# A change to a kernel

A Trainium2 kernel in raw Bass. Each change is traced through the code before it is run; then its result is given, and at the end why.

## The kernel

This version passes the check below. Parts that the changes do not touch are left out, as marked.

~~~python
import math
from contextlib import ExitStack
import concourse.bass as bass
from concourse import mybir
F32 = mybir.dt.float32
F16 = mybir.dt.float16
F32R = mybir.dt.float32r
I32 = mybir.dt.int32
ALU = mybir.AluOpType
ACT = mybir.ActivationFunctionType
AX_X = mybir.AxisListType.X
P = 128
# ... lines 13 to 16 left out
class Steps:
    def __init__(self, eng, sem, before):
        self.eng, self.sem, self.before, self.n = eng, sem, before, 0
    def __call__(self, ins):
        self.n += 1
        ins.then_inc(self.sem, 1)
        self.eng.wait_ge(self.sem, self.before + self.n)
def changed(n):
    return max(1, int(n * SPARSITY / 2))
def macaron_kernel(nc, x_in, Wqkv, bqkv, Wout, bout, proj, W1, b1, W2, b2, gamma, beta, Wr, br, out):
    B, S, C = x_in.shape
    H, D, M = proj.shape
    FF = W1.shape[1]
    E = Wr.shape[1]
    G = B * S // P
    SUB = 4
    T = SUB * P
    NT = G // SUB
    NSEQ = T // S
    FC = FF // P
    K2 = 2 * FC
    PAIRS = H // 2
    HG = 4
    GROUPS = H // HG
    SETS = GROUPS // 2
    COPIES = P // (HG * D)
# ... lines 43 to 49 left out
    with ExitStack() as ctx:
        def sb(name, shape, dt=F32):
            return ctx.enter_context(nc.sbuf_tensor(name, shape, dt))
        def bank(name):
            return ctx.enter_context(nc.psum_tensor(name, [P, 512], F32))
        def sem(name):
            return ctx.enter_context(nc.semaphore(name))
# ... lines 57 to 60 left out
        w2 = [sb("w2_clean", [P, FC, P]), sb("w2_perturbed", [P, FC, P])]
        b1c = [sb("b1_clean", [P, FC]), sb("b1_perturbed", [P, FC])]
        b2c = [sb("b2_clean", [P, 1]), sb("b2_perturbed", [P, 1])]
# ... lines 64 to 80 left out
        w1h = [sb("w1h_clean", [P, FC, P], F32R), sb("w1h_perturbed", [P, FC, P], F32R)]
        w1l = [sb("w1l_clean", [P, FC, P], F32R), sb("w1l_perturbed", [P, FC, P], F32R)]
# ... lines 83 to 87 left out
        ab1 = sb("abs_b1", [P, FC])
        ab2 = sb("abs_b2", [P, 1])
        b_scaled = sb("b_scaled", [P, FC])
# ... lines 91 to 99 left out
        n_less = sb("n_less", [P, FC + 1])
        n_more = sb("n_more", [P, FC + 1])
# ... lines 102 to 105 left out
        eps_tile = sb("eps_tile", [P, SUB])
        spare = sb("spare", [P, 1])
        gelu_warm = sb("gelu_warm", [P, 1])
# ... lines 109 to 111 left out
        zeros = sb("zeros", [P, SUB])
# ... lines 113 to 116 left out
        xnTh = sb("xnTh", [P, T], F32R)
        xnTl = sb("xnTl", [P, T], F32R)
# ... lines 119 to 134 left out
        hid, yT = qf, kf[0:2]
        with ExitStack() as first_ffn:
            xnT_all = first_ffn.enter_context(nc.sbuf_tensor("xnT_all", [P, NT, T], F32))
            ytok_all = first_ffn.enter_context(nc.sbuf_tensor("ytok_all", [P, NT, SUB, C], F32))
            def fsb(name, shape, dt=F32):
                return first_ffn.enter_context(nc.sbuf_tensor(name, shape, dt))
            z_all = fsb("z_all", [P, G, E])
            zmax_all = fsb("zmax_all", [P, G])
            ez_all = fsb("ez_all", [P, G, E])
            rstd2_all = fsb("rstd2_all", [P, G])
# ... lines 145 to 148 left out
            with ExitStack() as search:
                def ssb(name, shape, dt=F32):
                    return search.enter_context(nc.sbuf_tensor(name, shape, dt))
                below = [ssb(f"below{g}", [P, 2, FF], F16) for g in range(2)]
                compared = ssb("compared", [P, 2, 2, FF], F16)
                ab1_row = ssb("abs_b1_row", [P, FF])
                ab2_row = ssb("abs_b2_row", [P, C])
                mag_w1 = ssb("abs_w1", [P, FF])
                scaled_w1 = ssb("scaled_w1", [P, FF])
                proj_copies = ssb("proj_copies", [P, H * M], F32R)
# ... lines 159 to 171 stand in the diff
        qk_stack = sb("qk_stack", [P, 2, GROUPS, T], F32R)
        aw = [sb(f"aw{i}", [P, NSEQ, 2, 2, AW]) for i in range(2)]
        ctxT = [sb(f"ctxT{i}", [P, T]) for i in range(2)]
        ctxv = sb("ctxv", [P, T])
        den = sb("den", [P, T])
# ... lines 177 to 181 left out
        bk = [bank(f"bank{i}") for i in range(8)]
        X_BANK = bk[7]
# ... lines 184 to 187 left out
        Y_BANK = [bk[3], bk[4]]
        YTOK_BANK = bk[5]
        L_BANK = bk[6]
        DIAG_BANK = [[bk[2], bk[3]], [bk[0], bk[1]]]
        CROSS_BANK = [bk[4], bk[5]]
# ... lines 193 to 199 stand in the diff
        w_loaded = sem("w_loaded")
        cols_loaded = sem("cols_loaded")
        late_loaded = sem("late_loaded")
# ... lines 203 to 226 left out
        weights_ready = sem("weights_ready")
# ... lines 228 to 240 left out
        feat_w_ready = sem("feat_w_ready")
        proj_placed = sem("proj_placed")
        b_ready = sem("b_ready")
# ... lines 244 to 255 stand in the diff
        logT_ready = sem("logT_ready")
        z_psum = sem("z_psum")
        z_step = sem("z_step")
        z_ready = sem("z_ready")
        z_raw_ready = sem("z_raw_ready")
        z_all_step = sem("z_all_step")
# ... lines 262 to 264 left out
        again_step = sem("again_step")
        xnT_split_again = sem("xnT_split_again")
        bias_step = sem("bias_step")
# ... lines 268 to 271 left out
        hid_psum = sem("hid_psum")
        hid_ready = sem("hid_ready")
        hid_used = sem("hid_used")
        y_ready = sem("y_ready")
        ytok_psum = sem("ytok_psum")
        y_added = sem("y_added")
        qk_psum = sem("qk_psum")
        qk_high_ready = sem("qk_high_ready")
        qk_low_ready = sem("qk_low_ready")
        stacked = [sem(f"stacked{g}") for g in range(GROUPS)]
        feat_psum = sem("feat_psum")
        feat_ready = sem("feat_ready")
        key_ready = sem("key_ready")
        shift_step = sem("shift_step")
        shift_ready = sem("shift_ready")
        v_psum = sem("v_psum")
        v_ready = sem("v_ready")
# ... lines 289 to 382 left out
        def _(act):
# ... lines 384 to 395 left out
            def ffn_body(t, n, first=False, last=False):
                for k in range(K2):
# ... lines 398 to 403 left out
                    nc.scalar.activation(hid[k % 4][:, :], H_BANK[k % 3][:, :], ACT.Gelu_apprx_tanh,
                                         bias=b1c[e][:, c:c + 1]).then_inc(hid_ready, 1)
# ... lines 406 to 408 left out
                    if k == 2 and not first:
                        act.wait_ge(hid_used, K2 * t)
                        nc.scalar.activation(yT[1][:, :], Y_BANK[1][:, :], ACT.Identity,
                                             bias=b2c[1][:, 0:1]).then_inc(y_ready, 1)
                    if k == 6:
                        act.wait_ge(hid_used, K2 * t + FC)
                        nc.scalar.activation(yT[0][:, :], Y_BANK[0][:, :], ACT.Identity,
                                             bias=b2c[0][:, 0:1]).then_inc(y_ready, 1)
# ... lines 417 to 421 left out
                if last:
                    act.wait_ge(hid_used, K2 * (t + 1))
                    nc.scalar.activation(yT[1][:, :], Y_BANK[1][:, :], ACT.Identity,
                                         bias=b2c[1][:, 0:1]).then_inc(y_ready, 1)
# ... lines 426 to 431 left out
            def gelu(e, q, k):
                act.wait_ge(hid_psum, q + k + 1)
                if e == 1 or not isinstance(q, int):
                    act.wait_ge(hid_used, q + k - 3)
                nc.scalar.activation(hid[k][:, :], (PH_BANK[k] if e else H_BANK[k % 2])[:, :], ACT.Gelu_apprx_tanh,
                                     bias=b1c[e][:, k:k + 1]).then_inc(hid_ready, 1)
            def clean_body(t, first, last):
                if first:
                    cnt_copy(0, 1)
                gelu(0, FC * t, 0)
                gelu(0, FC * t, 1)
                if first:
                    act.wait_ge(setup_psum, 1)
                    nc.scalar.copy(wv_t[:, :].rearrange("p (y o c) -> p y o c", y=2, o=SETS),
                                   TOK_BANK[:, 0:P].rearrange("p (o y c) -> p y o c", y=2, o=SETS)).then_inc(setup_copied, 1)
                    nc.scalar.copy(wout_t[:, :], TOK_BANK[:, P:2 * P]).then_inc(setup_copied, 1)
                    qk_cols = TOK_BANK[:, 2 * P:4 * P].rearrange("p (a o) -> p a o", a=2)
                    nc.scalar.copy(wqk_h[:, :, :], qk_cols).then_inc(setup_copied, 1)
                    nc.scalar.copy(wqk_t[:, :, :], qk_cols).then_inc(setup_copied, 1)
                act.wait_ge(logT_psum, t + 1)
                nc.scalar.copy(logT[:, :], L_BANK[:, 0:P]).then_inc(logT_ready, 1)
                if not last:
                    cnt_copy(2 * t + 1, 0)
                if not first:
                    ytok_keep(t - 1)
                gelu(0, FC * t, 2)
                act.wait_ge(z_psum, t + 1)
                nc.scalar.copy(z_all[:, bass.ds(t * SUB, SUB), :],
                               L_BANK[:, P:2 * P].rearrange("p (g w) -> p g w", g=SUB)[:, :, 0:E]).then_inc(z_raw_ready, 1)
                if not last:
                    cnt_copy(2 * t + 1, 1)
                gelu(0, FC * t, 3)
                if not last:
                    cnt_copy(2 * t + 2, 0)
                    act.wait_ge(xnT_kept, t + 1)
                    act.wait_ge(xnT_psum, t + 2)
                    nc.scalar.copy(xnTh[:, :], X_BANK[:, :]).then_inc(xnTh_step, 1)
                    xnT_copy(t + 1)
# ... lines 470 to 490 stand in the diff
                if to_last == 1:
# ... lines 492 to 506 stand in the diff
                    act.wait_ge(feat_psum, 4 * (GROUPS * i + g) + 2 * (a + 1))
                    if y == 0 and not (first and g < 2):
                        act.wait_ge(cross_psum, 2 * (GROUPS * i + g - 1))
                    if first and g == 0 and a == 1:
                        act.wait_ge(ytok_psum, 2 * NT)
                    nc.scalar.activation(dst[2 * (g % 2) + y][:, :], src[y][:, :], ACT.Relu).then_inc(feat_ready, 1)
            def normalise(n, tile):
                act.wait_ge(shift_ready, n - NT - 1)
                act.wait_ge(xnT_psum, n)
                for g in range(SUB):
                    last = nc.scalar.activation(xn[:, g, :], x[:, bass.ds(tile * SUB + g, 1), :], ACT.Identity,
                                                bias=shift[:, g:g + 1], scale=rstd[:, g:g + 1])
                last.then_inc(xn_ready, 1)
# ... lines 520 to 526 left out
            def qk_high(i, a, src=X_BANK):
                act.wait_ge(qk_psum, 2 * i + a + 1)
                if not (isinstance(i, int) and i == 0):
                    for g in range(GROUPS):
                        act.wait_ge(stacked[g], 16 * COPIES * i)
                nc.scalar.activation(qk_part[0][:, a, :], src[:, :], ACT.Identity,
                                     bias=bqk_sb[:, a:a + 1]).then_inc(qk_high_ready, 1)
            def ctx_copy(i, o, first=False):
# ... lines 535 to 539 left out
                nc.scalar.activation(ctxT[o][:, :], C_BANK[:, :], ACT.Identity,
                                     bias=delta_col[:, 0:1]).then_inc(ctxT_ready, 1)
# ... lines 542 to 567 left out
            nc.scalar.copy(xnTh[:, :], X_BANK[:, :]).then_inc(xnTh_step, 1)
            xnT_copy(0)
            act.wait_ge(b_loaded, 16 * N_B)
            clean_body(0, True, False)
            with act.Fori(1, NT - 1) as i:
# ... lines 573 to 589 stand in the diff
            attn_body(1, 4, second=True)
            with act.Fori(2, NT - 2) as i:
                attn_body(i, (i + 3) % NT)
# ... lines 593 to 599 left out
        def _(pool):
            nc.gpsimd.memset(minus_half[:, :], -0.5).then_inc(const_step, 1)
            nc.gpsimd.memset(eps_tile[:, :], EPS).then_inc(const_step, 1)
# ... lines 603 to 650 left out
            def hid_low(u, k):
# ... lines 652 to 657 left out
                nc.gpsimd.tensor_tensor(hidl[k % 4], hid[k % 4][:, :], hidh[k % 4].bitcast(F32),
                                        ALU.subtract).then_inc(low_pool, 1)
# ... lines 660 to 670 left out
            def split_w2(e):
                nc.gpsimd.tensor_copy(w2h[e][:, :, :], w2[e][:, :, :]).then_inc(w2_rounded, 1)
                pool.wait_ge(w2_rounded, e + 1)
                nc.gpsimd.tensor_tensor(w2l[e][:, :, :], w2[e][:, :, :], w2h[e][:, :, :].bitcast(F32),
                                        ALU.subtract).then_inc(w2_split, 1)
            def bout_add(i):
                xt = x[:, bass.ds(i * SUB, SUB), :]
                nc.gpsimd.tensor_tensor(xt, xt, bout_rows[:, :].unsqueeze(1).to_broadcast([P, SUB, C]),
                                        ALU.add).then_inc(bout_added, 1)
            def rows_low(n, high, low):
                pool.wait_ge(xnT_ready, n + 1)
                pool.wait_ge(xnTh_step, n + 1)
                nc.gpsimd.tensor_tensor(low[:, :], xnT[:, :], high[:, :].bitcast(F32),
# ... lines 684 to 690 stand in the diff
                pool.wait_ge(den_step, SUB * (i + 1))
                if not first:
                    pool.wait_ge(attn_psum, i)
                nc.gpsimd.tensor_tensor(ctxnT[:, :], ctxv[:, :], rden[:, :], ALU.mult).then_inc(ctxn_ready, 1)
            def attn_body(i, first=False, second=False, before_last=False, last=False):
# ... lines 696 to 706 left out
            nc.gpsimd.tensor_copy(w1h[0][:, :, :], w1[0][:, :, :]).then_inc(w1h_ready, 1)
            rstd_pow(0)
            pool.wait_ge(w1h_ready, 1)
            nc.gpsimd.tensor_tensor(w1l[0][:, :, :], w1[0][:, :, :], w1h[0][:, :, :].bitcast(F32),
                                    ALU.subtract).then_inc(clean_ready, 1)
            def keep_xnT(t):
                pool.wait_ge(xnT_ready, t + 1)
                nc.gpsimd.tensor_copy(xnT_all[:, bass.ds(t, 1), :], xnT[:, :]).then_inc(xnT_kept, 1)
# ... lines 715 to 719 left out
            def clean_body(t):
                rstd_pow(t + 1)
                second_norm(t + 1, t + 1, rstd2_all[:, bass.ds((t + 1) * SUB, SUB)])
                clean_low(t + 1)
                keep_xnT(t + 1)
# ... lines 725 to 751 left out
            clean_body(8)
            pool.wait_ge(proj_rounded, 1)
            nc.gpsimd.tensor_tensor(proj_copies[:, :], proj_copies[:, :].bitcast(F32), proj_parts[:, :].bitcast(F32),
                                    ALU.subtract).then_inc(feat_w_ready, 1)
            clean_body(9)
# ... lines 757 to 768 stand in the diff
                step(nc.gpsimd.tensor_tensor(t_, t_, s_, ALU.add))
                step(nc.gpsimd.tensor_scalar(s_, clean[:, :], SCALE, None, ALU.mult))
# ... lines 771 to 814 stand in the diff
            attn_body(2)
            pool.wait_ge(weights_ready, 2)
            for e in range(2):
                split_w2(e)
            with pool.Fori(3, NT - 2) as i:
# ... lines 820 to 827 left out
        def _(dve):
# ... lines 829 to 847 left out
            def stats_part(g, tile):
                V.bn_stats(bn6[:, g, :], x[:, bass.ds(tile * SUB + g, 1), :]).then_inc(stats_step, 1)
# ... lines 850 to 854 left out
                last.then_inc(stats_ready, 1)
            def stats(n, tile):
# ... lines 857 to 870 stand in the diff
                                           ALU.bitwise_or))
                compare(g)
# ... lines 873 to 890 left out
            def normalise(n, tile):
                dve.wait_ge(rstd_ready, n + 1)
                for g in range(SUB):
                    last = normalise_part(g, tile)
                last.then_inc(xn_ready, 1)
            def split(high, low, src, step, count, split_ready):
                V.tensor_copy(high[:, :], src).then_inc(step, 1)
                dve.wait_ge(step, count)
                V.tensor_tensor(low[:, :], src, high[:, :].bitcast(F32), ALU.subtract).then_inc(split_ready, 1)
# ... lines 900 to 902 left out
            def add_expert(t, e, tile):
# ... lines 904 to 908 left out
                last.then_inc(y_added, 1)
            def probabilities(t, powers):
                dve.wait_ge(ez_ready, t - NT + 1)
                step = Steps(dve, prob_step, 4 * (t - NT))
                step(V.tensor_reduce(esum[:, :], powers[:, :, 1:E], AX_X, ALU.add))
                step(V.tensor_tensor(etot[:, :], esum[:, :], powers[:, :, 0], ALU.add))
                step(V.reciprocal(erec[:, :], etot[:, :]))
                V.scalar_tensor_tensor(out=prob[:, 0, :], in0=powers[:, :, 0], scalar=0.5, in1=erec[:, :],
# ... lines 917 to 923 stand in the diff
                propose(2 * t + 1, 0)
                stats_part(1, t + 1)
                test(2 * t + 1, 0)
# ... lines 927 to 932 stand in the diff
                dve.wait_ge(xnT_psum, t + 1)
                decide(2 * t + 2, 0)
                dve.wait_ge(rstd_ready, t + 2)
                normalise_part(0, t + 1)
                propose(2 * t + 2, 0)
                normalise_part(1, t + 1)
                test(2 * t + 2, 0)
                decide(2 * t + 2, 1)
                normalise_part(2, t + 1)
                propose(2 * t + 2, 1)
                normalise_part(3, t + 1).then_inc(xn_ready, 1)
                test(2 * t + 2, 1)
            def logits_shifted():
# ... lines 946 to 948 left out
                V.tensor_tensor(z_all[:, :, :], z_all[:, :, :], zmax_all[:, :].unsqueeze(2).to_broadcast([P, G, E]),
                                ALU.subtract).then_inc(z_all_ready, 1)
            def all_probabilities():
                dve.wait_ge(exp_ready, 1)
                step = Steps(dve, prob_all_ready, 0)
                step(V.tensor_reduce(esum_all[:, :], ez_all[:, :, 1:E], AX_X, ALU.add))
                step(V.tensor_tensor(etot_all[:, :], esum_all[:, :], ez_all[:, :, 0], ALU.add))
                step(V.reciprocal(erec_all[:, :], etot_all[:, :]))
                V.scalar_tensor_tensor(out=prob_all[:, 0, :], in0=ez_all[:, :, 0], scalar=0.5, in1=erec_all[:, :],
# ... lines 958 to 966 stand in the diff
                dve.wait_ge(y_added, 2 * t + 2)
                for g in range(SUB):
                    xt = x[:, bass.ds(t * SUB + g, 1), :]
                    last = V.scalar_tensor_tensor(out=xt, in0=PTOK_BANK[:, g * P:(g + 1) * P],
                                                  scalar=prob_all[:, 1, bass.ds(t * SUB + g, 1)], in1=xt, op0=ALU.mult,
                                                  op1=ALU.add)
                last.then_inc(y_added, 1)
            def add_clean(t):
                for g in range(SUB):
                    xt = x[:, bass.ds(t * SUB + g, 1), :]
                    done = V.scalar_tensor_tensor(out=xt, in0=ytok_all[:, bass.ds(t, 1), g, :],
# ... lines 978 to 1023 stand in the diff
            def hid_low(u, k):
                dve.wait_ge(hid_ready, K2 * (u + NT) + k + 1)
# ... lines 1026 to 1029 left out
                V.tensor_tensor(hidl[k % 4], hid[k % 4][:, :], hidh[k % 4].bitcast(F32),
                                ALU.subtract).then_inc(low_dve, 1)
            def ffn_body(u, following, odd, first=False, last=False):
# ... lines 1033 to 1044 left out
                V.tensor_tensor(z[:, :, :], z[:, :, :], zmax[:, :].unsqueeze(2).to_broadcast([P, SUB, E]),
                                ALU.subtract).then_inc(z_ready, 1)
# ... lines 1047 to 1109 left out
            def values(i, par, src=JOB_BANK):
                dve.wait_ge(v_psum, i + 1)
                rows = v_aug[par][:, :, :].rearrange("p s (y w) -> p (s y) w", y=2)[:, :, 0:2 * HG * VW]
                rows = rows.rearrange("p r (h w) -> p r h w", w=VW)[:, :, :, 0:2 * D:2]
                V.tensor_tensor(rows, src[:, :].rearrange("p (r h d) -> p r h d", h=2 * HG, d=D),
                                bv_wide[:, :, :].rearrange("p s (y h d) -> p (s y) h d", y=2, d=D),
                                ALU.add).then_inc(v_ready, 1)
# ... lines 1117 to 1153 left out
            V.tensor_tensor(xnTl[:, :], xnT[:, :], xnTh[:, :].bitcast(F32), ALU.subtract).then_inc(xnT_split, 1)
# ... lines 1155 to 1162 left out
            V.scalar_tensor_tensor(out=logit_b[:, :], in0=br_rows[:, :], scalar=LOG2E, in1=L_BANK[:, 2 * P:2 * P + E],
                                   op0=ALU.mult, op1=ALU.add).then_inc(logit_b_copied, 1)
# ... lines 1165 to 1168 left out
            dve.wait_ge(rows_loaded, 16 * N_ROWS)
            for dst, src in ((ab1, b1c[0]), (ab2, b2c[0]), (ab1_row, ab1_row), (ab2_row, ab2_row)):
                magnitude(dst[:, :], src[:, :]).then_inc(bias_step, 1)
# ... lines 1172 to 1185 stand in the diff
            def perturb_matrix(g, w):
                step(V.tensor_scalar(tier[:, :], mag[g][:, :], found[g][:, 1:2].bitcast(F32), -2.0, ALU.is_ge, ALU.mult))
                step(V.scalar_tensor_tensor(out=tier[:, :], in0=mag[g][:, :], scalar=found[g][:, 0:1].bitcast(F32),
                                            in1=tier[:, :], op0=ALU.is_le, op1=ALU.add))
                step(V.scalar_tensor_tensor(out=tier[:, :], in0=tier[:, :], scalar=-1.0, in1=scaled[g][:, :],
                                            op0=ALU.max, op1=ALU.mult))
                step(V.tensor_tensor(w[1][:, :, :].rearrange(flat), w[0][:, :, :].rearrange(flat), tier[:, :], ALU.add))
            dve.wait_ge(scaled_ready, 2)
            perturb_matrix(0, w1)
# ... lines 1195 to 1215 stand in the diff
            attn_body(1, 1, 4, second=True)
            with dve.Fori(2, NT - 2, 2) as i:
                attn_body(i, 0, (i + 3) % NT)
# ... lines 1219 to 1228 left out
        def _(pe):
            mm = nc.tensor.matmul
# ... lines 1231 to 1242 left out
            def xn_transposed(n, dst=X_BANK):
                pe.wait_ge(xn_ready, n + 1)
                for g in range(SUB):
                    last = nc.tensor.transpose(dst[:, g * P:(g + 1) * P], xn[:, g, :], ident[:, :])
                last.then_inc(xnT_psum, 1)
            def mm3(dst, wh, wl, high=xnTh, low=xnTl):
                mm(dst, wh, high[:, :], start=True, stop=False)
                mm(dst, wh, low[:, :], start=False, stop=False)
                return mm(dst, wl, high[:, :], start=False, stop=True)
# ... lines 1252 to 1277 left out
            def clean_body(t, first, last):
                def hidden(k):
                    if k >= 2:
                        pe.wait_ge(hid_ready, FC * t + k - 1)
                    mm(H_BANK[k % 2][:, :], w1h[0][:, k, :], xnTh[:, :], start=True, stop=False)
                    mm(H_BANK[k % 2][:, :], w1l[0][:, k, :], xnTh[:, :], start=False, stop=False)
                    if k == 0:
                        pe.wait_ge(xnT_split, t + 1)
                    mm(H_BANK[k % 2][:, :], w1h[0][:, k, :], xnTl[:, :], start=False, stop=True).then_inc(hid_psum, 1)
                def output(k):
                    pe.wait_ge(hid_ready, FC * t + k + 1)
                    mm(Y_BANK[0][:, :], w2[0][:, k, :], hid[k][:, :], start=(k == 0), stop=(k == FC - 1)).then_inc(hid_used, 1)
# ... lines 1290 to 1317 left out
                output(2)
                if not last:
                    count(2 * t + 2, 1)
# ... lines 1321 to 1363 stand in the diff
                    qk_projected(0, 0)
# ... lines 1365 to 1392 stand in the diff
            def ffn_hidden(t, k, odd):
                e, c = divmod(k, FC)
                pe.wait_ge(hid_ready, K2 * t + (k - 2 if k >= 3 else (k - 1 if k < 2 else -2)))
                high, low = (anTh, anTl) if odd else (xnTh, xnTl)
                mm3(H_BANK[k % 3][:, :], w1h[e][:, c, :], w1l[e][:, c, :], high, low).then_inc(hid_psum, 1)
            def ffn_output(u, k):
                e, c = divmod(k, FC)
                pe.wait_ge(hid_ready, K2 * (u + NT) + k + 1)
# ... lines 1401 to 1411 left out
                last.then_inc(hid_used, 1)
# ... lines 1413 to 1459 left out
            def qk_projected(i, a, dst=X_BANK):
                mm3(dst[:, :], wqk_h[:, a, :], wqk_l[:, a, :], anTh, anTl).then_inc(qk_psum, 1)
# ... lines 1462 to 1472 left out
            def scores(i, g, more):
# ... lines 1474 to 1476 left out
                for b in range(NSEQ):
# ... lines 1478 to 1480 left out
                    for y in range(2):
                        q, k = qf[2 * (g % 2) + y], kf[2 * (g % 2) + y]
                        for half in range(2):
                            cols = slice(b * S + half * P, b * S + (half + 1) * P)
# ... lines 1485 to 1548 left out
            def attn_body(i, par, first=False, second=False, last=False):
                for g in range(GROUPS):
# ... lines 1551 to 1563 left out
                    if g == 1 and not last:
                        pe.wait_ge(v_ready, i + 2)
# ... lines 1566 to 1575 left out
            clean_body(0, True, False)
            pe.wait_ge(setup_copied, 4)
            pe.wait_ge(logit_b_copied, 1)
            with pe.Fori(1, NT - 1) as i:
# ... lines 1580 to 1597 stand in the diff
            pe.wait_ge(proj_placed, 16 * COPIES // 2)
            features(0, 0)
            perturbed_transposed(NT - 1)
# ... lines 1601 to 1616 left out
def kernel(**inputs):
# ... lines 1618 to 1626 left out
    shape = arrays["in_L0_attn_x"].shape
# ... lines 1628 to 1631 left out
~~~

## The check

Each version is built for the chip and then run in the instruction-level simulator with its race detector on. The run must end, and the outputs must be finite and agree with the reference within bounds. A version can fail by a data race, a semaphore race, a deadlock, NaN or inf, wrong values, a read of memory that it has not written, or a refusal by the build. The simulator fills memory that was never written with NaN and refuses most reads of bytes that still belong to an earlier tile.

## Change 1, to the kernel above

~~~diff
--- before.py
+++ after.py
@@ -159,13 +159,6 @@
                 mag = [mag_w1, ssb("abs_w2", [P, FF])]
                 scaled = [scaled_w1, ssb("scaled_w2", [P, FF])]
                 tier = ssb("tier", [P, FF])
-            xpTh = fsb("xpTh", [P, T], F32R)
-            xpTl = fsb("xpTl", [P, T], F32R)
-            fh = [fsb(f"first_high{k}", [P, T], F32R) for k in range(FC)]
-            fl = [fsb(f"first_low{k}", [P, T], F32R) for k in range(FC)]
-            pw2h = fsb("pw2h", [P, FC, P], F32R)
-            pw2l = fsb("pw2l", [P, FC, P], F32R)
-            ROWS_OF = [(xpTh, xpTl), (xnTh, xnTl)]
         w2h = [sb("w2h_clean", [P, FC, P], F32R), sb("w2h_perturbed", [P, FC, P], F32R)]
         w2l = [sb("w2l_clean", [P, FC, P], F32R), sb("w2l_perturbed", [P, FC, P], F32R)]
         qk_part = [sb("qk_high", [P, 2, T], F32R), sb("qk_low", [P, 2, T], F32R)]
@@ -193,7 +186,7 @@
         Q_BANK, KEY_BANK = [bk[0], bk[4]], [bk[1], bk[5]]
         JOB_BANK = bk[2]
         PH_BANK = [bk[0], bk[1], bk[2], bk[4]]
-        PY_BANK, PTOK_BANK = [bk[5], bk[3]], bk[6]
+        PY_BANK, PTOK_BANK = bk[5], bk[6]
         C_BANK = bk[6]
         w1_loaded = sem("w1_loaded")
         w2_loaded = sem("w2_loaded")
@@ -244,12 +237,6 @@
         z_normed = sem("z_normed")
         exp_ready = sem("exp_ready")
         prob_all_ready = sem("prob_all_ready")
-        first_w2h = sem("first_w2h")
-        first_w2_split = sem("first_w2_split")
-        first_high_act = sem("first_high_act")
-        first_high_pool = sem("first_high_pool")
-        first_low_dve = sem("first_low_dve")
-        first_low_pool = sem("first_low_pool")
         ratio_step = sem("ratio_step")
         rstd2_ready = sem("rstd2_ready")
         logT_psum = sem("logT_psum")
@@ -470,21 +457,14 @@
                     cnt_copy(2 * t + 2, 1)
                 act.wait_ge(hid_used, FC * (t + 1))
                 nc.scalar.activation(yT[0][:, :], Y_BANK[0][:, :], ACT.Identity, bias=b2c[0][:, 0:1]).then_inc(y_ready, 1)
-            def first_high(t, k):
-                act.wait_ge(hid_ready, FC * (t + NT) + k + 1)
-                nc.scalar.copy(fh[k][:, :], hid[k][:, :]).then_inc(first_high_act, 1)
-            def perturbed_y(t, par):
-                act.wait_ge(hid_used, FC * (t + NT + 1))
-                nc.scalar.activation(yT[1][:, :], PY_BANK[par][:, :], ACT.Identity, bias=b2c[1][:, 0:1]).then_inc(y_ready, 1)
-            def perturbed_body(t, par, first=False, to_last=None):
+            def perturbed_body(t, first=False, to_last=None):
                 q = FC * (t + NT)
                 gelu(1, q, 0)
-                if to_last == 1:
-                    qk_high(0, 0)
                 gelu(1, q, 1)
-                first_high(t, 1)
                 if first:
                     ytok_keep(NT - 1, PTOK_BANK)
+                gelu(1, q, 2)
+                gelu(1, q, 3)
                 if to_last == 2:
                     act.wait_ge(xnT_kept, NT)
                     xnT_copy(NT)
@@ -492,15 +472,16 @@
                     qk_high(0, 1)
                 if to_last == 0:
                     xnT_copy(NT + 1)
-                gelu(1, q, 2)
-                if not first:
-                    perturbed_y(t - 1, 1 - par)
-                gelu(1, q, 3)
-                if to_last != 0:
-                    first_high(t, 3)
                 if first:
                     act.wait_ge(z_all_ready, 1)
                     nc.scalar.activation(ez_all[:, :, :], z_all[:, :, :], ACT.Exp, scale=1.0 / LOG2E).then_inc(exp_ready, 1)
+                    act.wait_ge(b_ready, 2)
+                act.wait_ge(hid_used, FC * (t + NT + 1))
+                nc.scalar.activation(yT[1][:, :], PY_BANK[:, :], ACT.Identity, bias=b2c[1][:, 0:1]).then_inc(y_ready, 1)
+                if first:
+                    nc.scalar.activation(gelu_warm[:, :], eps_tile[:, 0:1], ACT.Gelu_apprx_tanh)
+                if to_last == 2:
+                    qk_high(0, 0)
             def features(i, g, first):
                 for a, y in ((0, 0), (0, 1), (1, 1)):
                     src, dst = ((Q_BANK, qf), (KEY_BANK, kf))[a]
@@ -573,17 +554,13 @@
                 clean_body(i, False, False)
             clean_body(NT - 1, False, True)
             act.wait_ge(b_ready, 1)
-            act.wait_ge(weights_ready, 1)
-            act.wait_ge(proj_placed, 16 * COPIES // 2)
             act.wait_ge(late_loaded, 16 * N_LATE)
-            perturbed_body(0, 0, first=True)
-            with act.Fori(1, NT - 3, 2) as i:
-                perturbed_body(i, 1)
-                perturbed_body(i + 1, 0)
-            perturbed_body(NT - 3, 1, to_last=2)
-            perturbed_body(NT - 2, 0, to_last=1)
-            perturbed_body(NT - 1, 1, to_last=0)
-            perturbed_y(NT - 1, 1)
+            perturbed_body(0, first=True)
+            with act.Fori(1, NT - 3) as i:
+                perturbed_body(i)
+            perturbed_body(NT - 3, to_last=2)
+            perturbed_body(NT - 2, to_last=1)
+            perturbed_body(NT - 1, to_last=0)
             act.wait_ge(delta_ready, 1)
             features(0, 0, True)
             attn_body(0, 3, first=True)
@@ -684,7 +661,7 @@
                                         ALU.subtract).then_inc(xnT_split, 1)
             def rows_shift(n):
                 pool.wait_ge(rstd_ready, n + 1)
-                step = Steps(pool, shift_step, n - NT - 1)
+                step = Steps(pool, shift_step, n - NT - 2)
                 step(nc.gpsimd.tensor_tensor(mean_rstd[:, :], mv[:, :, 0], rstd[:, :], ALU.mult))
                 nc.gpsimd.tensor_tensor(shift[:, :], zeros[:, :], mean_rstd[:, :], ALU.subtract).then_inc(shift_ready, 1)
             def ctx_multiplied(i, first=False):
@@ -757,12 +734,11 @@
             pool.wait_ge(setup_copied, 4)
             nc.gpsimd.tensor_tensor(wqk_l[:, :, :], wqk_t[:, :, :], wqk_h[:, :, :].bitcast(F32),
                                     ALU.subtract).then_inc(feat_w_ready, 1)
-            with pool.Fori(10, NT - 3) as i:
+            with pool.Fori(10, NT - 1) as i:
                 clean_body(i)
             pool.wait_ge(bias_step, 4 + 2 * (FC + 1))
             step = Steps(pool, b_perturb_step, 0)
-            for cols, clean, pert, few in ((slice(0, FC), b1c[0], b1c[1], changed(FF) - 1),
-                                           (slice(FC, FC + 1), b2c[0], b2c[1], changed(C) - 1)):
+            def bias_perturbed(cols, clean, pert, few):
                 t_, s_ = b_tier[:, 0:clean.shape[1]], b_scaled[:, 0:clean.shape[1]]
                 step(nc.gpsimd.tensor_scalar(t_, n_more[:, cols], float(few), -2.0, ALU.is_le, ALU.mult))
                 step(nc.gpsimd.tensor_scalar(s_, n_less[:, cols], float(few), None, ALU.is_le))
@@ -771,44 +747,22 @@
                 step(nc.gpsimd.tensor_scalar(t_, t_, -1.0, None, ALU.max))
                 step(nc.gpsimd.tensor_tensor(t_, t_, s_, ALU.mult))
                 step(nc.gpsimd.tensor_tensor(pert[:, :], clean[:, :], t_, ALU.add))
-            nc.gpsimd.memset(b_scaled[:, :], 0.0).then_inc(b_ready, 1)
-            with pool.Fori(NT - 3, NT - 1) as i:
-                clean_body(i)
+            bias_perturbed(slice(0, FC), b1c[0], b1c[1], changed(FF) - 1)
+            nc.gpsimd.memset(zeros[:, :], 0.0).then_inc(b_ready, 1)
             pool.wait_ge(z_raw_ready, NT)
             pool.wait_ge(logit_b_copied, 1)
             pool.wait_ge(rstd2_ready, NT)
-            step = Steps(pool, z_all_step, 0)
-            step(nc.gpsimd.tensor_tensor(z_all[:, :, :], z_all[:, :, :],
-                                         rstd2_all[:, :].unsqueeze(2).to_broadcast([P, G, E]), ALU.mult))
+            z_step_ = Steps(pool, z_all_step, 0)
+            z_step_(nc.gpsimd.tensor_tensor(z_all[:, :, :], z_all[:, :, :],
+                                            rstd2_all[:, :].unsqueeze(2).to_broadcast([P, G, E]), ALU.mult))
             nc.gpsimd.tensor_tensor(z_all[:, :, :], z_all[:, :, :],
                                     logit_b[:, :].unsqueeze(1).to_broadcast([P, G, E]), ALU.add).then_inc(z_normed, 1)
-            pool.wait_ge(first_w2h, 1)
-            nc.gpsimd.tensor_tensor(pw2l[:, :, :], w2[1][:, :, :], pw2h[:, :, :].bitcast(F32),
-                                    ALU.subtract).then_inc(first_w2_split, 1)
-            def first_split(t, k):
-                pool.wait_ge(hid_ready, FC * (t + NT) + k + 1)
-                nc.gpsimd.tensor_copy(fh[k][:, :], hid[k][:, :]).then_inc(first_high_pool, 1)
-                if k == 0:
-                    pool.wait_ge(first_high_pool, 2 * t + 1)
-                else:
-                    pool.wait_ge(first_high_pool, 2 * t + 2)
-                nc.gpsimd.tensor_tensor(fl[k][:, :], hid[k][:, :], fh[k][:, :].bitcast(F32),
-                                        ALU.subtract).then_inc(first_low_pool, 1)
-            def perturbed_body(t):
-                first_split(t, 0)
-                first_split(t, 2)
-            pool.wait_ge(proj_placed, 16 * COPIES // 2)
-            for t in range(4):
-                perturbed_body(t)
+            bias_perturbed(slice(FC, FC + 1), b2c[0], b2c[1], changed(C) - 1)
+            nc.gpsimd.memset(zeros[:, :], 0.0).then_inc(b_ready, 1)
             rstd_pow(NT)
-            for t in range(4, NT - 2):
-                perturbed_body(t)
             rstd_pow(NT + 1)
-            perturbed_body(NT - 2)
-            first_split(NT - 1, 0)
             rstd_pow(NT + 2)
-            nc.gpsimd.memset(zeros[:, :], 0.0).then_inc(shift_step, 1)
-            pool.wait_ge(shift_step, 1)
+            pool.wait_ge(b_ready, 2)
             rows_shift(NT + 2)
             attn_body(0, first=True)
             attn_body(1, second=True)
@@ -857,14 +811,13 @@
                 for g in range(SUB):
                     stats_part(g, tile)
                 stats_end(n)
-            def rank_biases(chunks):
-                for c in chunks:
-                    if c >= 2:
-                        dve.wait_ge(bias_step, 4 + 2 * (c - 1))
-                    one, every = (ab1[:, c:c + 1], ab1_row) if c < FC else (ab2[:, 0:1], ab2_row)
-                    for way, (n_, op) in enumerate(((n_less, ALU.is_lt), (n_more, ALU.is_gt))):
-                        V.tensor_scalar(compared[:, way, c % 2, 0:every.shape[1]], every[:, :], one, None, op, ALU.add,
-                                        accum_out=n_[:, c:c + 1]).then_inc(bias_step, 1)
+            def rank_bias(c, way):
+                if c >= 2:
+                    dve.wait_ge(bias_step, 4 + 2 * (c - 1))
+                one, every = (ab1[:, c:c + 1], ab1_row) if c < FC else (ab2[:, 0:1], ab2_row)
+                n_, op = ((n_less, ALU.is_lt), (n_more, ALU.is_gt))[way]
+                V.tensor_scalar(compared[:, way, c % 2, 0:every.shape[1]], every[:, :], one, None, op, ALU.add,
+                                accum_out=n_[:, c:c + 1]).then_inc(bias_step, 1)
             first_step = Steps(dve, search_step, 0)
             def first_trial(g):
                 first_step(V.tensor_tensor(trial[g][:, :], found[g][:, :], bits[:, 0:1].to_broadcast([P, 2]),
@@ -917,7 +870,7 @@
                                        op0=ALU.mult, op1=ALU.mult)
                 step(V.scalar_tensor_tensor(out=prob[:, 1, :], in0=esum[:, :], scalar=0.5, in1=erec[:, :],
                                             op0=ALU.mult, op1=ALU.mult))
-            def clean_body(t):
+            def clean_body(t, rank=None):
                 decide(2 * t + 1, 0)
                 dve.wait_ge(rstd2_ready, t + 1)
                 stats_part(0, t + 1)
@@ -927,6 +880,8 @@
                 stats_part(2, t + 1)
                 stats_part(3, t + 1)
                 stats_end(t + 1)
+                if rank is not None:
+                    rank_bias(rank // 2, rank % 2)
                 decide(2 * t + 1, 1)
                 propose(2 * t + 1, 1)
                 test(2 * t + 1, 1)
@@ -958,9 +913,8 @@
                                        op0=ALU.mult, op1=ALU.mult)
                 step(V.scalar_tensor_tensor(out=prob_all[:, 1, :], in0=esum_all[:, :], scalar=0.5, in1=erec_all[:, :],
                                             op0=ALU.mult, op1=ALU.mult))
-            def split_again(t, par):
-                high, low = ROWS_OF[par]
-                split(high, low, xnT_all[:, bass.ds(t, 1), :].rearrange("p a t -> p (a t)"), again_step, t + 1,
+            def split_again(t):
+                split(xnTh, xnTl, xnT_all[:, bass.ds(t, 1), :].rearrange("p a t -> p (a t)"), again_step, t + 1,
                       xnT_split_again)
             def add_perturbed(t):
                 dve.wait_ge(ytok_psum, NT + t + 1)
@@ -978,46 +932,35 @@
                                                   scalar=prob_all[:, 0, bass.ds(t * SUB + g, 1)], in1=xt, op0=ALU.mult,
                                                   op1=ALU.add)
                 done.then_inc(y_added, 1)
-            def first_low(t, k):
-                dve.wait_ge(hid_ready, FC * (t + NT) + k + 1)
-                if k == 1:
-                    dve.wait_ge(first_high_act, 2 * t + 1)
-                else:
-                    dve.wait_ge(first_high_act, 2 * t + 2)
-                V.tensor_tensor(fl[k][:, :], hid[k][:, :], fh[k][:, :].bitcast(F32), ALU.subtract).then_inc(first_low_dve, 1)
-            def perturbed_body(t, par, first=False, third=False, to_last=None):
+            def perturbed_body(t, first=False, third=False, to_last=None):
                 if to_last == 2:
                     normalise(NT, 0)
-                if to_last != 0:
-                    dve.wait_ge(hid_psum, FC * (t + NT))
-                    split_again(t + 1, 1 - par)
                 if to_last == 1:
                     qk_low(0, 0)
+                    normalise(NT + 1, 1)
+                if to_last == 0:
+                    values(0, 0, X_BANK)
+                if not first:
+                    add_perturbed(t - 1)
+                if third:
+                    stats(NT, 0)
                 if to_last == 2:
                     stats(NT + 1, 1)
-                if not first:
-                    add_clean(t)
-                first_low(t, 1)
+                dve.wait_ge(hid_psum, FC * (t + NT + 1))
+                if to_last != 0:
+                    split_again(t + 1)
                 if to_last == 2:
                     split_xnT(NT, anTh, anTl)
                 if to_last == 1:
                     qk_low(0, 1)
-                    normalise(NT + 1, 1)
-                    stats(NT + 2, 2)
                 if to_last == 0:
                     split_xnT(NT + 1, anTh, anTl)
-                else:
-                    first_low(t, 3)
                 if first:
                     all_probabilities()
                     dve.wait_ge(ytok_kept, NT)
-                    add_clean(t)
-                else:
-                    add_perturbed(t - 1)
-                if third:
-                    stats(NT, 0)
+                add_clean(t)
                 if to_last == 1:
-                    values(0, 0, X_BANK)
+                    stats(NT + 2, 2)
             def hid_high(u, k):
                 dve.wait_ge(hid_ready, K2 * (u + NT) + k + 1)
                 V.tensor_copy(hidh[k % 4], hid[k % 4][:, :]).then_inc(high_dve, 1)
@@ -1172,14 +1115,13 @@
             clean_body(2)
             dve.wait_ge(x_loaded, 16 * (N_X - 1))
             dve.wait_ge(bias_step, 4)
-            for c in range(FC + 1):
-                rank_biases(range(c, c + 1))
-                clean_body(3 + c)
+            for r in range(2 * (FC + 1)):
+                clean_body(3 + r, rank=r)
             dve.wait_ge(late_ready, 1)
             V.tensor_tensor(delta_rows[:, :], delta_rows[:, :], ident[:, :], ALU.mult).then_inc(delta_step, 1)
             dve.wait_ge(delta_step, 1)
             V.tensor_reduce(delta_col[:, :], delta_rows[:, :], AX_X, ALU.add).then_inc(delta_ready, 1)
-            with dve.Fori(4 + FC, NT - 1) as i:
+            with dve.Fori(5 + 2 * FC, NT - 1) as i:
                 clean_body(i)
             search_end()
             step = Steps(dve, perturb_step, 0)
@@ -1195,21 +1137,20 @@
             V.tensor_copy(w1h[1][:, :, :], w1[1][:, :, :]).then_inc(w1h_p_ready, 1)
             dve.wait_ge(w1h_p_ready, 1)
             V.tensor_tensor(w1l[1][:, :, :], w1[1][:, :, :], w1h[1][:, :, :].bitcast(F32), ALU.subtract).then_inc(weights_ready, 1)
-            split_again(0, 0)
+            dve.wait_ge(hid_psum, FC * NT)
+            split_again(0)
             perturb_matrix(1, w2)
-            V.tensor_copy(pw2h[:, :, :], w2[1][:, :, :]).then_inc(first_w2h, 1)
             V.memset(spare[:, :], 0.0).then_inc(weights_ready, 1)
             logits_shifted()
             dve.wait_ge(bv_ready, SUB)
-            perturbed_body(0, 0, first=True)
-            perturbed_body(1, 1)
-            perturbed_body(2, 0, third=True)
-            with dve.Fori(3, NT - 3, 2) as i:
-                perturbed_body(i, 1)
-                perturbed_body(i + 1, 0)
-            perturbed_body(NT - 3, 1, to_last=2)
-            perturbed_body(NT - 2, 0, to_last=1)
-            perturbed_body(NT - 1, 1, to_last=0)
+            perturbed_body(0, first=True)
+            perturbed_body(1)
+            perturbed_body(2, third=True)
+            with dve.Fori(3, NT - 3) as i:
+                perturbed_body(i)
+            perturbed_body(NT - 3, to_last=2)
+            perturbed_body(NT - 2, to_last=1)
+            perturbed_body(NT - 1, to_last=0)
             add_perturbed(NT - 1)
             key_features(0, 0, True)
             attn_body(0, 0, 3, first=True)
@@ -1321,43 +1262,46 @@
                 output(3)
                 if not last:
                     total(2 * t + 2, 1)
-            def perturbed_body(t, par, first=False, second=False, to_last=None):
-                high, low = ROWS_OF[par]
+            def perturbed_body(t, first=False, second=False, to_last=None):
                 def hidden(k):
                     if first and k < 2:
                         pe.wait_ge(hid_ready, FC * NT)
                     else:
                         pe.wait_ge(hid_ready, FC * (t + NT) + k - 3)
-                    mm3(PH_BANK[k][:, :], w1h[1][:, k, :], w1l[1][:, k, :], high, low).then_inc(hid_psum, 1)
+                    mm3(PH_BANK[k][:, :], w1h[1][:, k, :], w1l[1][:, k, :]).then_inc(hid_psum, 1)
+                def output(k):
+                    start, stop = k == 0, k == FC - 1
+                    pe.wait_ge(hid_ready, FC * (t + NT) + k + 1)
+                    mm(PY_BANK[:, :], w2[1][:, k, :], hid[k][:, :], start=start, stop=stop).then_inc(hid_used, 1)
                 pe.wait_ge(xnT_split_again, t + 1)
                 hidden(0)
+                hidden(1)
                 if first:
-                    hidden(1)
                     pe.wait_ge(z_raw_ready, NT)
                     pe.wait_ge(logit_b_copied, 1)
                     clean_transposed(NT - 1, PTOK_BANK)
                     pe.wait_ge(ytok_kept, NT - 1)
-                    hidden(2)
+                else:
+                    perturbed_transposed(t - 1, second)
+                hidden(2)
+                if first:
                     hidden(3)
-                    pe.wait_ge(first_w2_split, 1)
+                    pe.wait_ge(weights_ready, 2)
+                    output(0)
                 else:
-                    perturbed_output(t - 1, 1 - par, 1)
-                    if to_last == 2:
-                        xn_transposed(NT)
-                    hidden(1)
-                    if to_last == 1:
-                        pe.wait_ge(qk_low_ready, 1)
-                        qk_projected(0, 1)
-                    perturbed_output(t - 1, 1 - par, 2)
-                    hidden(2)
-                    if to_last == 0:
-                        pe.wait_ge(v_ready, 1)
-                        xn_transposed(NT + 1)
-                    perturbed_output(t - 1, 1 - par, 3)
+                    output(0)
                     hidden(3)
-                perturbed_output(t, par, 0)
-                if not first:
-                    perturbed_transposed(t - 1, second)
+                output(1)
+                if to_last == 2:
+                    xn_transposed(NT)
+                if to_last == 1:
+                    pe.wait_ge(qk_low_ready, 1)
+                    qk_projected(0, 1)
+                if to_last == 0:
+                    pe.wait_ge(v_ready, 1)
+                    xn_transposed(NT + 1)
+                output(2)
+                output(3)
                 if to_last == 2:
                     pe.wait_ge(feat_w_ready, 2)
                     pe.wait_ge(xnT_split, NT + 1)
@@ -1365,28 +1309,12 @@
                 if to_last == 1:
                     pe.wait_ge(qk_low_ready, 2)
                     v_projected(0, X_BANK)
-            def perturbed_output(t, par, k, whole=False):
-                dst, start, stop = PY_BANK[par], k == 0, k == FC - 1
-                if whole:
-                    pe.wait_ge(hid_ready, FC * (t + NT) + k + 1)
-                    last = mm(dst[:, :], w2[1][:, k, :], hid[k][:, :], start=start, stop=stop)
-                else:
-                    if k % 2 == 1:
-                        pe.wait_ge(first_high_act, 2 * t + k // 2 + 1)
-                        pe.wait_ge(first_low_dve, 2 * t + k // 2 + 1)
-                    else:
-                        pe.wait_ge(first_high_pool, 2 * t + k // 2 + 1)
-                        pe.wait_ge(first_low_pool, 2 * t + k // 2 + 1)
-                    mm(dst[:, :], pw2h[:, k, :], fh[k][:, :], start=start, stop=False)
-                    mm(dst[:, :], pw2h[:, k, :], fl[k][:, :], start=False, stop=False)
-                    last = mm(dst[:, :], pw2l[:, k, :], fh[k][:, :], start=False, stop=stop)
-                last.then_inc(hid_used, 1)
             def perturbed_transposed(t, first=False):
                 pe.wait_ge(y_ready, NT + t + 1)
                 if first:
                     pe.wait_ge(ytok_kept, NT)
                 else:
-                    pe.wait_ge(y_added, 2 * t + 2)
+                    pe.wait_ge(y_added, 2 * t + 1)
                 for g in range(SUB):
                     last = nc.tensor.transpose(PTOK_BANK[:, g * P:(g + 1) * P], yT[1][:, g * P:(g + 1) * P], ident[:, :])
                 last.then_inc(ytok_psum, 1)
@@ -1580,18 +1508,13 @@
                 clean_body(i, False, False)
             clean_body(NT - 1, False, True)
             pe.wait_ge(weights_ready, 1)
-            perturbed_body(0, 0, first=True)
-            perturbed_body(1, 1, second=True)
-            with pe.Fori(2, NT - 4, 2) as i:
-                perturbed_body(i, 0)
-                perturbed_body(i + 1, 1)
-            perturbed_body(NT - 4, 0)
-            perturbed_body(NT - 3, 1, to_last=2)
-            perturbed_body(NT - 2, 0, to_last=1)
-            perturbed_body(NT - 1, 1, to_last=0)
-            perturbed_output(NT - 1, 1, 1)
-            perturbed_output(NT - 1, 1, 2, whole=True)
-            perturbed_output(NT - 1, 1, 3, whole=True)
+            perturbed_body(0, first=True)
+            perturbed_body(1, second=True)
+            with pe.Fori(2, NT - 3) as i:
+                perturbed_body(i)
+            perturbed_body(NT - 3, to_last=2)
+            perturbed_body(NT - 2, to_last=1)
+            perturbed_body(NT - 1, to_last=0)
             pe.wait_ge(wout_placed, 16 * H)
             pe.wait_ge(qk_low_ready, 2)
             pe.wait_ge(v_ready, 1)
~~~

### Trace

1. Hunks in order.
- SBUF: xpTh/xpTl, fh, fl, pw2h/pw2l and ROWS_OF go. The later tensors w2h, w2l, qk_part and qk_stack keep their place.
- PY_BANK becomes bk[5] alone. Six semaphores go.
- ACT: first_high and perturbed_y go. perturbed_body issues four gelus, then the PY_BANK evacuation, with `b_ready, 2` when first and a gelu_warm write. qk_high(0, 0) moves to the end of body NT-3. The prologue loses the weights_ready and proj_placed waits.
- Pool: the shift_step base drops by one, the clean loop is merged, the biases are perturbed in two parts, the first_split work goes, and the zeros memset is issued twice.
- DVE: rank_bias runs once per clean body, the Fori starts at 5 + 2*FC, split_again always writes xnTh/xnTl, and add_perturbed(t-1) comes before add_clean(t).
- PE: output(k) uses w2[1] and hid directly, and the transposed wait becomes 2*t+1.

2. Operands. The new `mm(PY_BANK[:, :], w2[1][:, k, :], hid[k][:, :], ...)` is F32 by F32, 128 columns stationary and 512 moving, into one bank. It has the same form as the clean output. w2[1] is written by perturb_matrix(1, w2), whose last step is waited for before `weights_ready` reaches 2. PE has `pe.wait_ge(weights_ready, 2)` before output(0). The start flag is on k=0 and no other group uses bk[5] while this one is open.

3. Is PY_BANK free at output(0) of body t? For t=0, PE waits `weights_ready, 2` before output(0), which DVE raises after search_end, its last read of bk[5]. For t≥1, perturbed_transposed(t-1) precedes it and waits `y_ready, NT + t`, so ACT has finished reading. ACT reads only after `hid_used, FC*(t+NT+1)`. The bank is never shared in time.

4. yT[1]: ACT writes it in body t after all four outputs, and PE issued transposed(t-1) before output(0). MATMULs complete in program order by the Trainium skill's TensorE page, so the WAR is covered. hid[k]: gelu waits hid_used q+k-3, the output(k) of the previous body. PH_BANK[k]: hidden waits FC*(t+NT)+k-3, the previous gelu k.

5. xnTh/xnTl now have one copy. In body t DVE waits `hid_psum, FC*(t+NT+1)` before split_again(t+1), so all hidden matmuls of t are complete. For tile 0, `dve.wait_ge(hid_psum, FC * NT)` covers the clean hidden matmuls. The logits matmuls are in lines left out. ACT's logT copy precedes gelu 2, which limits where they can sit. again_step counts t+1 as before.

6. y_added. add_perturbed(t) keeps `dve.wait_ge(y_added, 2 * t + 2)`. With a base of 0, body 1 would see 1 where 2 is needed. Does this hang? Resolve it on the passing code: there, add_perturbed(NT-1) has NT cleans and NT-1 perturbed adds before it, 2NT-1, and needs 2NT. A base of one must therefore exist in unseen lines. With base 1 the new order gives: clean(0) 2, add_perturbed(0) needs 2; then 3; clean(1) 4, add_perturbed(1) needs 4. The last needs 2NT and has 1+NT+NT-1. No stall follows.

7. The PE wait 2*t+1 must cover add_perturbed(t-1). The value after it is 1+t+t = 2t+1, exactly. At t=1 it is 3, after add_perturbed(0). At t=NT-1 it is 2NT-1, also reached. PTOK_BANK is therefore free when it is overwritten.

8. Bias ranking: r runs 0..9 with FC=4, so c=0..4 and both ways. For c=2 the wait is bias_step 6, where 4+2 were made by c=0. The total is 14, which is Pool's `4 + 2 * (FC + 1)`. Clean bodies 3..12 are consumed and Fori starts at 13. NT is not printed, and the loop needs NT-1 above 13; resident x, xnT_all and ytok_all make 16 plausible.

9. Pool b_ready: the first memset follows the b1c[1] step and its wait, and ACT waits 1 before gelu(1,...). The second follows b2c[1], and ACT waits 2 before its first use. The two zeros writes are separated by waits on later Pool instructions. rows_shift reads zeros after `b_ready, 2`. shift_step: for NT+2 the base is 0 and the wait is 1; for NT+3 the base is 1. Nothing is off by one. Steps on b_perturb_step continues one count over both calls, and z uses the separate z_step_.

10. First body for deadlock. PE hidden 0, 1; ACT gelus, then ytok_keep after clean_transposed; PE hidden 2, 3; DVE w2, logits_shifted (needs z_normed, which Pool gives before b_ready 2); ACT Exp; exp_ready; DVE probabilities. PE outputs need weights_ready 2, issued before logits_shifted. There is no cycle. The gelu_warm write is read by nobody printed.

11. Tail. In body NT-3, DVE normalise(NT), PE transposes after output(1), ACT copies after its gelus, DVE split_xnT after the hid_psum wait, PE qk_projected(0,0), ACT qk_high(0,0). In body NT-2, qk_low(0,0) gives 1, PE projects a=1, ACT qk_high(0,1), DVE qk_low(0,1), PE v_projected. In body NT-1, values gives v_ready 1 before xn_transposed(NT+1). X_BANK passes from reader to writer with a wait each time. mv and rstd: stats(NT+2) follows normalise(NT+1).

12. Overlay. w2h, w2l (8 KiB) and qk_part (8 KiB) lie over xnT_all slots 0..7, dead by then. qk_stack starts at 16 KiB; with four groups it covers slots 8..15. Previously split_again(NT-1) came before qk_low(0,0); now qk_low(0,0) is first and split_again(NT-1) reads slot 15 afterwards. A stacking DMA started on qk_high_ready 2 could overlap that read, while one started on qk_low_ready 2 follows it, because qk_low(0,1) is issued after split_again(NT-1). The DMA's waits are in lines left out, so this stays open and no fault is shown.

13. The removed ACT waits on weights_ready and proj_placed guarded writes into fh and fl, which lay over the search buffers. ACT no longer writes there in this phase. PE keeps `proj_placed` before features(0, 0).

14. Weighing. All printed counts agree and no cycle was found. The riskiest access is split_again(NT-1) reading xnT_all under qk_stack, closed only if stacking waits for the second qk_low_ready. Next is the shared xnTh, closed by `dve.wait_ge(hid_psum, FC * (t + NT + 1))`. The forecast is a pass, with a data race as the main alternative.

Verdict before the run: it passes the check (chance of passing: 69 in 100).

### Result

The version failed with a data race.

~~~text
PsumBankConflict: PSUM bank conflict (core 0): Activation READ(bank5) and the earlier PE WRITE(bank5) both use PSUM bank 5, partitions 0-31, and nothing orders them: the earlier instruction is PE instruction #1427 and engine Activation is only synchronized with PE instructions through #1423.
Prior Instruction I-4639 :  PE Matmult out=[dt.float32@bank5_set:[[512, 128], [1, 512]]] in=[dt.float32r@qk_stack_set+264192:[[4096, 64], [1, 512]], dt.float32r@proj_parts_set+65664:[[1024, 64], [1, 128]]] start_tensor_calc=True stop_tensor_calc=True tile_size=(64, 128) tile_position=(64, 0)  update:S[feat_psum]++1
Current Instruction I-512 : ACT Activation wait:S[hid_used]>=128 out=[dt.float32@kf1_set:[[512, 128], [1, 512]]] in=[dt.float32@bank5_set:[[512, 128], [1, 512]], dt.float32@b2_perturbed_set:[[1, 128], [1, 1]], 1, 0] func=ActivationFunctionType.Identity  update:S[y_ready]++1
~~~

## Trying a fix

The prior instruction is PE #1427, a matmul of `features(0, 0)` from qk_stack into bank 5, which is `KEY_BANK[1]`. The current one is ACT's read of `PY_BANK` into yT[1] (kf1). Its wait, hid_used>=128, is FC*(t+NT+1) at t=NT-1 with FC 4 and NT 16, so it is the last perturbed body. That wait orders ACT after the last output, likely #1423, but PE goes straight on to `features(0, 0)` and waits for y_ready only afterwards, in `perturbed_transposed(NT - 1)`. Before the change the last tile used bk[3]; `PY_BANK, PTOK_BANK = bk[5], bk[6]` puts it in a key bank, which trace step 3 missed. PE must wait for that read, y_ready 2*NT, before its features. Earlier bodies already wait in `perturbed_transposed(t - 1)`, so only the tail lacks it.

~~~diff
--- before.py
+++ after.py
@@ -1520,4 +1520,5 @@
             pe.wait_ge(v_ready, 1)
             pe.wait_ge(proj_placed, 16 * COPIES // 2)
+            pe.wait_ge(y_ready, 2 * NT)
             features(0, 0)
             perturbed_transposed(NT - 1)
~~~

ACT's last evacuation makes y_ready 2*NT, the count that `perturbed_transposed(NT - 1)` already awaits, so bank 5 is read before `features(0, 0)` overwrites it. ACT needs only gelus, hid_used and the transpose of NT+1, all issued earlier by PE, so no cycle arises. The remaining risk is a hidden later fault, mainly stacking into qk_stack against `split_again(NT - 1)`; the run reached features without reporting it. A pass is likelier than not. Chance of passing: 80 in 100.

The patched version passed the check.

The run confirms that the wait on `y_ready` cures the fault in the check (not run on a chip). It gives up overlapping all of `features(0, 0)`, its query matmuls too, with the last evacuation. "PE must wait" is too strong: `PY_BANK` = bk[3], the last tile's bank before change 1, also keeps the pair apart. "all issued earlier by PE" is loose: ACT issues the gelus, and PE their matmuls. The waits inside `xnT_copy` are in lines left out, so "ACT needs only" is not shown by the printed code; that no deadlock arises is shown by the run.

## Why change 1 failed

A TensorE write to a PSUM bank that reuses it has to be ordered after another engine's last read of that bank in the same quadrant, whatever name the bank goes by. Before change 1 the last body had par 1 and `PY_BANK[1]` was bk[3], outside `Q_BANK` and `KEY_BANK`. Body NT-2 used bk[5], but PE passed its `y_ready` wait before features.

A run on a chip could go wrong, because nothing orders the two accesses. The Trainium skill's PSUM page says that a TensorE write and a ScalarE read on one bank and quadrant at the same time raise `PSUM_COLLISION`, and that the colliding read mostly gets wrong data. If they do not overlap and the matmul with start set runs first, it has replaced y before it is read; only an evacuation that happens to finish before that matmul is sure to give the right values.

The trace in hindsight. Step 3 went wrong. It checked output(0) of each body against the previous evacuation and concluded "The bank is never shared in time". It did not ask who writes bk[5] after the last body, although `Q_BANK, KEY_BANK = [bk[0], bk[4]], [bk[1], bk[5]]` stood beside the changed line. Step 13 named `features(0, 0)` but looked only at `proj_placed`.

Step 14 then ranked the wrong risk first. The overlay of step 12, `qk_stack` over the last slot of `xnT_all`, is unconfirmed: the patched version keeps those lines and passed, and the message does not concern them. Step 8's guess of 16 for NT is borne out by the `hid_used` count in the message.

To carry over. When a PSUM buffer is moved to fewer or other banks, list every alias of the banks it now uses and check the last trip: the next phase's first write to such a bank has to be ordered after the final evacuation, and a wait that comes one call after that write does not do it.
